# A change to a kernel

A Trainium2 kernel in raw Bass. Each change is traced through the code before it is run; then its result is given, and at the end why.

## The inputs

From the reference program:

~~~python
kernel_name = 'mk_xattn_ffn_d2_seqx_r8_34f4f8'
~~~

The reference program's inputs, by name, type and shape:

~~~text
x: float32 [64, 64, 256]
ctx_2048: float32 [64, 64, 256]
L0_xattn_w_in: float32 [192, 64]
L0_xattn_b_in: float32 [192]
L0_xattn_w_out: float32 [64, 64]
L0_xattn_b_out: float32 [64]
L0_xattn_w_ct: float32 [64, 64]
L0_xattn_b_ct: float32 [64]
L0_ffn_weight: float32 [256, 256]
L0_ffn_scale: float32 [256]
L1_xattn_Wq: float32 [64, 64]
L1_xattn_bq: float32 [64]
L1_xattn_Wk: float32 [64, 64]
L1_xattn_bk: float32 [64]
L1_xattn_Wv: float32 [64, 64]
L1_xattn_bv: float32 [64]
L1_xattn_Wo: float32 [64, 64]
L1_xattn_bo: float32 [64]
L1_ffn_w_up_q: int32 [1024, 256]
L1_ffn_w_up_scale: float32 [1024, 4]
L1_ffn_b_up: float32 [1024]
L1_ffn_w_up_lora_a: float32 [256, 16]
L1_ffn_w_up_lora_b: float32 [16, 1024]
L1_ffn_w_down_q: int32 [256, 1024]
L1_ffn_w_down_scale: float32 [256, 16]
L1_ffn_b_down: float32 [256]
L1_ffn_w_down_lora_a: float32 [1024, 16]
L1_ffn_w_down_lora_b: float32 [16, 256]
~~~

## The kernel

This version passes the check below. Parts that the changes do not touch are left out, as marked.

~~~python
import concourse.bass as bass
from concourse import mybir
from contextlib import ExitStack
BATCH = 64
CH = 64
T = 256
HEADS = 8
HD = CH // HEADS
BAND = 64
FF = 1024
RANK = 16
QBLOCK = 64
P = 128
PAIRS = BATCH // 2
HPP = 2 * HEADS
PARTS = 3
SPLIT_ROWS = PARTS * PARTS * HD
SHIFT_ROW = 96
LN_EPS = 1e-5
FFN_EPS = 1e-7
MAX_NORM = 0.99
OUTSIDE = -1.0e30
WIN = T // 2 + BAND
RING = 3
FFN_BLOCKS = 8
VALUES_AT = (3, 2)
X_CHUNKS = 4
EARLY = PAIRS // X_CHUNKS
FF0_RING = 4
FF0_LAG = (2, 2, 4)
FIRST_CHUNK, SECOND_CHUNK = 6, 16
SCORE_BANKS = 3
AHEAD = 3
V_STEP = 4 * 32 + HD + 1
MINUS_ONES = -(1.0 + 383 / 2 ** 16)
COPY_ROW = 72
def at(r, k, ring=RING):
    i, u = r
    t = u + k
    return (i + t // ring, t % ring)
def num(r, ring=RING):
    return r[0] * ring + r[1]
def active(r, ring=RING):
    return not isinstance(r[0], int) or 0 <= num(r, ring) < PAIRS
JOBS = {
# ... lines 46 to 48 left out
FIRST_FULL, LAST_FULL = 2, PAIRS - 1 - AHEAD
def job_order(layer, bank, name, pair):
    jobs = [j for j in JOBS[bank] if layer == 0 or j[0] != "mix"]
    place = [j[0] for j in jobs].index(name)
    r = at(pair, -jobs[place][1])
    if isinstance(r[0], int):
        if not active(pair):
            return None
        n = sum(0 <= q + d < PAIRS for q in range(-AHEAD, num(r)) for _, d in jobs)
        return n + sum(0 <= num(r) + d < PAIRS for _, d in jobs[:place])
    before = sum(0 <= q + d < PAIRS for q in range(-AHEAD, FIRST_FULL) for _, d in jobs)
    return num(r) * len(jobs) + (before - FIRST_FULL * len(jobs) + place)
def build(nc, a, out):
# ... lines 62 to 64 left out
    ALU = mybir.AluOpType
    ACT = mybir.ActivationFunctionType
    AX = mybir.AxisListType
# ... lines 68 to 71 left out
    with stack:
        def sb(name, shape, dt=fp32):
            return stack.enter_context(nc.sbuf_tensor(name, shape, dt))
        def sem(name):
            return stack.enter_context(nc.semaphore(name))
        X = sb("X", [P, PAIRS, T])
# ... lines 78 to 97 left out
        gain = sb("gain", [P, PAIRS])
# ... lines 99 to 101 left out
        V = sb("V", [P, RING, 2 * 4 * V_STEP])
# ... lines 103 to 117 left out
        band_raw = rot[:, :, :].rearrange("p a t -> p (a t)")[:, 0:2 * WIN]
        ff = sb("ff", [P, PAIRS, T])
        ff0_xT = [probs[:, n // 2, n % 2 * T:(n % 2 + 1) * T] for n in range(FF0_RING)]
        ff0_xn = [probs[:, 2 + n // 2, n % 2 * T:(n % 2 + 1) * T] for n in range(FF0_RING)]
        junk = probs[:, 4, :].rearrange("p (a t) -> p a t", a=2)
        xT = (Ks[:, 0:2, :, :].rearrange("p a h t -> p (a h t)").bitcast(fp32)[:, 0:4 * T * 2]
              .rearrange("p (a b t) -> p a b t", a=2, b=2))
        ffn_raw = ff[:, 0:PAIRS // 2, :].rearrange("p (n k) t -> p n (k t)", k=2).bitcast(i32)
        ffn_scaled = ff[:, PAIRS // 2:PAIRS, :].rearrange("p (n k) t -> p n (k t)", k=2)
        lora = probs[0:RANK, :, :].rearrange("p h t -> p (h t)")
        lora_in = lora[:, 0:T + FF]
# ... lines 129 to 131 left out
        bank = [stack.enter_context(nc.psum_tensor(f"bank{n}", [P, 512], fp32)) for n in range(8)]
# ... lines 133 to 151 left out
        x_vec = sem("x_vec")
        prep_ps = sem("prep_ps")
        prep_read = sem("prep_read")
        table_in = sem("table_in")
        dequant = sem("dequant")
        ffn_ready = sem("ffn_ready")
        ff0_scaled = sem("ff0_scaled")
        ln_vec = sem("ln_vec")
        ff_vec = sem("ff_vec")
        ln_var = sem("ln_var")
        ln_std = sem("ln_std")
        ln_ready = sem("ln_ready")
        L = []
        for l in range(2):
            L.append({n: sem(f"L{l}_{n}") for n in (
                "xn_ready", "side_in0", "side_in1", "side_in2", "A_filled", "A_read", "B_filled", "B_read", "q_high", "k_high",
                "q_mid", "k_mid", "q_parts", "k_parts", "turned", "rot_mul", "rot_sum", "q_in0", "q_in1", "q_in2", "k_in0", "k_in1", "k_in2",
                "stack_in0", "stack_in1", "stack_in2", "scored", "maxed", "max_step0", "max_step1", "max_parts0", "max_parts1", "max_in0", "max_in1", "shifted", "exped",
                "masked", "mask_step", "pv_done", "heads_out", "rcp_done", "mixed", "relued", "gated")})
        f_xn = sem("f_xn")
        f_xT = sem("f_xT")
        f_xTs = sem("f_xTs")
        f_mm = sem("f_mm")
        f_sq = sem("f_sq")
        f_keep = sem("f_keep")
        f_norm = sem("f_norm")
        f_root = sem("f_root")
        f_tanh = sem("f_tanh")
        f_step = sem("f_step")
        f_upd = sem("f_upd")
        g_xn = sem("g_xn")
        g_xT = sem("g_xT")
        g_xTs = sem("g_xTs")
        g_bias = sem("g_bias")
        g_up = sem("g_up")
        g_relu = sem("g_relu")
        g_down = sem("g_down")
        g_upd = sem("g_upd")
        SCALE = float(HD) ** -0.5
        win_of = [WIN, T]
        start_of = [lambda blk: blk * BAND, lambda blk: 0]
        STACK_IN = PARTS * 16
        HB = FF // P
        CONSTS = 2
        PREP_JOBS = {-4: range(0, 2), -3: range(2, 5), -2: range(5, 8)}
        PREP_BLOCKS = FFN_BLOCKS
        PREP_BANKS = bank[2:5]
        JOBS_A = len(JOBS["A"]) * PAIRS
        FF0_LOADS = 4
        NORM_STEPS = 6
        CHUNK = 4
        chunk_xn = [xn[:, 0, :], xn[:, 1, :], side[:, 0, :], side[:, 1, :]]
        def upper(part):
            return part.bitcast(bf16)[:, 1::2]
        def bank_of(pair, h):
            return score_bank[(HPP * pair[1] + h) % SCORE_BANKS]
        def iterations(e, body, extra=None, last=True, first=-AHEAD, loop_from=1):
            for n in range(first, loop_from * RING):
                body((n // RING, n % RING))
                if extra:
                    extra(n)
            with e.Fori(loop_from, (LAST_FULL + 1) // RING) as i:
                for u in range(RING):
                    body((i, u))
            for n in range((LAST_FULL + 1) // RING * RING, PAIRS + (1 if last else 0)):
                body((n // RING, n % RING))
                if extra:
                    extra(n)
        def ff0_steps(step, between):
            for n in range(PAIRS + max(FF0_LAG)):
                between(n)
                step((n // FF0_RING, n % FF0_RING))
        def early(n, heads=range(HPP)):
            return (n // RING, n % RING), heads
        def ff0_early(pair):
            return isinstance(pair[0], int) and num(pair, FF0_RING) < 2 * FF0_RING - FF0_LAG[0]
        def ff0_bank(pair):
            return bank[2 + (pair[1] % 2 if ff0_early(pair) else pair[1])]
        TAIL = ((PAIRS - 1) // RING, (PAIRS - 1) % RING)
        TAIL_NORM = PAIRS - CHUNK
        def wait_job(e, s, l, b, name, pair, what):
            n = job_order(l, b, name, pair)
            if n is not None:
                e.wait_ge(s[f"{b}_{what}"], n + 1)
        def wait_bank(e, s, l, b, name, pair):
            n = job_order(l, b, name, pair)
            if not (isinstance(n, int) and n == 0):
                e.wait_ge(s[f"{b}_read"], n)
        def wait_some(e, s, value):
            if not (isinstance(value, int) and value <= 0):
                e.wait_ge(s, value)
        def wait_apart(e, *waits):
            for w, v in waits:
                if v is not None and not (isinstance(v, int) and v <= 0):
                    e.wait_ge(w, v)
                    if not isinstance(v, int):
                        e.sem_inc(passed, 1)
        def job_wait(s, l, b, name, pair, what):
            n = job_order(l, b, name, pair)
            return s[f"{b}_{what}"], None if n is None else n + 1
        block = stack.enter_context(nc.Block())
        def sync_attention(e, l):
            s = L[l]
            q_stack, k_stack = Qs[:, :, :, :].tensor, Ks[:, :, :, :].tensor
            def load_side(pair):
                if not active(pair):
                    return
                if l == 0:
                    wait_apart(e, (s["gated"], num(pair) - RING + 1))
                else:
                    wait_apart(e, job_wait(s, l, "A", "v", at(pair, -RING), "filled"))
                e.dma_start(side[:, pair[1], :], ctx_dram[l][num(pair)]).then_inc(s[f"side_in{pair[1]}"], 16)
# ... lines 264 to 278 left out
            def replicate(pair):
                if not active(pair):
                    return
                u = pair[1]
                first = u * slot
                e.wait_ge(s[f"q_in{u}"], (pair[0] + 1) * PARTS * 16)
                for i in range(1, PARTS):
                    e.dma_start(Qs[i * n:(i + 1) * n, u, :, :], Qs[0:n, u, :, :]).then_inc(s[f"stack_in{u}"], 16)
                e.wait_ge(s[f"k_in{u}"], (pair[0] + 1) * PARTS * 16)
                e.dma_start(bass.AP(k_stack, first, [[row, SPLIT_ROWS], [1, slot]]),
                            bass.AP(k_stack, first + COPY_ROW * row, [[row, n], [0, PARTS], [1, slot]])
                            ).then_inc(s[f"stack_in{u}"], 16)
            def shift_rows(pair, half):
                if not active(pair):
                    return
                wait_job(e, s, l, *(("A", "max0"), ("B", "max1"))[half], pair, "read")
                e.dma_start(Qs[SHIFT_ROW:SHIFT_ROW + PARTS, pair[1], half * HEADS:(half + 1) * HEADS, :],
                            max_rows[:, half, :]).then_inc(s[f"max_in{half}"], 16)
            def load_ffn(r):
                if l == 0 and not isinstance(r[0], int) and r[1] == 0:
                    block = r[0] - 1
                    e.dma_start(ffn_raw[:, bass.ds(block, 1), :], a["ffn_q"][:, bass.ds(block, 1), :]).then_inc(ffn_in, 16)
                    e.dma_start(ffn_scaled[:, bass.ds(block, 1), :],
                                a["ffn_s"][:, bass.ds(block, 1), :]).then_inc(ffn_in, 16)
            def iteration(r):
                load_ffn(r)
                load_side(at(r, AHEAD + 1 if l else 0))
                lay_out(at(r, 2))
                shift_rows(r, 1)
                replicate(at(r, 2))
                shift_rows(at(r, 1), 0)
# ... lines 310 to 314 left out
            def load_x(c):
                e.dma_start(X[:, c * EARLY:(c + 1) * EARLY, :],
                            x_dram[:, c * EARLY:(c + 1) * EARLY, :]).then_inc(x_in[c], 16)
# ... lines 318 to 334 left out
        def tensor_attention(e, l, extra=None):
            s = L[l]
            w = att_w[l]
            WQ, WK, WV, WO = 0, 1, 2, 3
# ... lines 339 to 392 left out
            def project(b, name, pair, weight, source, wait):
                if not active(pair):
                    return
                wait()
                wait_bank(e, s, l, b, name, pair)
                nc.tensor.matmul(job_bank[b][:, 0:T], w[:, weight, :], source,
                                 start=True, stop=True).then_inc(s[f"{b}_filled"], 1)
            def cross_mix(pair):
                if not active(pair):
                    return
                wait_apart(e, (s["gated"], num(pair) + 1), (s["A_read"], job_order(l, "A", "mix", pair)))
                for here, there in ((slice(0, CH), slice(CH, P)), (slice(CH, P), slice(0, CH))):
                    last = nc.tensor.matmul(job_bank["A"][there, 0:T], w[here, 4, here], gated[here, :],
                                            start=True, stop=True)
                last.then_inc(s["A_filled"], 1)
            def project_out(pair):
                if not active(pair):
                    return
                wait_apart(e, job_wait(s, l, "B", "back", pair, "read"))
                for here in (slice(0, CH), slice(CH, P)) if l == 0 else (slice(0, P),):
                    last = nc.tensor.matmul(job_bank["B"][here, 0:T], w[here, WO, here], mixed_in[here, :],
                                            start=True, stop=True)
                last.then_inc(s["B_filled"], 1)
            def project_v(pair):
                if not active(pair):
                    return
                src = side if l else xn
                wait_bank(e, s, l, "A", "v", pair)
                for blk in range(2):
                    last = nc.tensor.matmul(job_bank["A"][:, blk * P:(blk + 1) * P],
                                            src[:, pair[1], blk * P:(blk + 1) * P], w[:, WV, :],
                                            start=True, stop=True)
                last.then_inc(s["A_filled"], 1)
            def turn_max(b, pair, half):
                if not active(pair):
                    return
                wait_apart(e, (s[f"{b}_read"], job_order(l, b, f"max{half}", pair)),
                        (s[f"max_parts{half}"], num(pair) + 1))
                nc.tensor.transpose(max_bank[b],
                                    upper(row_max[:, pair[1], half, :, :].rearrange("p n h -> p (n h)")),
                                    ident16[:, :]).then_inc(s[f"{b}_filled"], 1)
            def turn_heads(pair):
                if not active(pair):
                    return
                wait_bank(e, s, l, "A", "heads", pair)
                e.wait_ge(s["heads_out"], num(pair) + 1)
                for blk in range(2):
                    for seq in range(2):
                        last = nc.tensor.transpose(job_bank["A"][:, (2 * blk + seq) * P:(2 * blk + seq + 1) * P],
                                                   heads_sb[:, seq * T + blk * P:seq * T + (blk + 1) * P],
                                                   ident[:, :])
                last.then_inc(s["A_filled"], 1)
            def turn_back(pair):
                if not active(pair):
                    return
                wait_bank(e, s, l, "B", "back", pair)
                wait_job(e, s, l, "A", "heads", pair, "read")
                for blk in range(2):
                    last = nc.tensor.transpose(job_bank["B"][:, blk * P:(blk + 1) * P],
                                               normed[:, pair[1], blk, :, :].rearrange("p a c -> p (a c)"), ident[:, :])
                last.then_inc(s["B_filled"], 1)
            tail = {0: lambda: values_group(TAIL, 3), 2: lambda: turn_heads(TAIL), 4: lambda: turn_back(TAIL),
                    5: lambda: project_out(TAIL)}
            if l == 0:
                tail[6] = lambda: cross_mix(at(TAIL, -1))
                tail[8] = lambda: cross_mix(TAIL)
            def iteration(r, heads=range(HPP)):
                p1, p2, p3, m1 = at(r, 1), at(r, 2), at(r, AHEAD), at(r, -1)
                for h in heads:
                    if h == 3:
                        turn_max("B", r, 1)
                    if h == 1:
                        project("A", "q", p3, WQ, xn[:, p3[1], :],
                                lambda: e.wait_ge(s["xn_ready"], num(p3) + 1))
                    if h == 4 + l:
                        project("B", "k", p3, WK,
                                (side if l else xn)[:, p3[1], :],
                                lambda: l and e.wait_ge(s[f"side_in{p3[1]}"], (p3[0] + 1) * 16))
                    if h == 5:
                        turn_heads(m1)
                    if h == 8:
                        turn_back(m1)
                    if h == 8:
                        project_v(p2)
                    if h == 10:
                        project_out(m1)
                    if h == 10 and l == 0:
                        cross_mix(at(r, -2))
                    if h == 12:
                        turn_max("A", p1, 0)
                    score_head(p1, h)
                    shifted_head(r, h)
                    if h % 4 == VALUES_AT[l]:
                        values_group(m1 if h < 4 else r, (h // 4 - 1) % 4)
            def run(first):
                iterations(e, iteration, extra and (lambda n: extra(e, n)), last=False, first=first)
# ... lines 489 to 515 left out
        def _(e):
# ... lines 517 to 521 left out
            def ff0(pair):
# ... lines 523 to 532 left out
                if active(late, FF0_RING):
                    e.wait_ge(f_xTs, n + 1)
                    wait_some(e, f_keep, n - 1 if ff0_early(late) else n - FF0_RING + 1)
                    for blk in range(2):
                        last = nc.tensor.matmul(ff0_bank(late)[:, 0:T], ff0_xT[u][:, blk * P:(blk + 1) * P],
# ... lines 538 to 543 left out
            def between(n):
                if n in tail:
                    tail[n]()
                if n == 22:
                    iteration(*early(-3))
                if n == 27:
                    iteration(*early(-2, range(0, 6)))
                if n == 34:
                    iteration(*early(-2, range(6, HPP)))
# ... lines 553 to 556 left out
            def turn_chunk(c, cu):
                for j in range(CHUNK):
                    e.wait_ge(g_xn, c * CHUNK + j + 1)
                    if j == 0:
                        wait_some(e, g_xTs, 2 * c)
                    for blk in range(2):
                        last = nc.tensor.transpose(bank[blk][:, j * P:(j + 1) * P],
                                                   chunk_xn[j][:, blk * P:(blk + 1) * P], ident[:, :])
                    last.then_inc(g_xT, 1)
            def up_chunk(c, cu, beside={}):
                e.wait_ge(g_xTs, 2 * c + 2)
                for hb in range(HB):
                    if hb in beside:
                        beside[hb]()
                    wait_some(e, g_relu, HB * c + hb - 1)
                    for blk in range(2):
                        last = nc.tensor.matmul(bank[2 + hb % 2][:, :], up_w[:, blk, hb * P:(hb + 1) * P],
                                                xT[:, cu, blk, :], start=(blk == 0), stop=(blk == 1))
                    last.then_inc(g_up, 1)
            def down_chunk(c, cu):
                e.wait_ge(g_relu, HB * c + HB)
                for j in range(CHUNK):
                    wait_some(e, g_upd, CHUNK * c + j - 1)
                    for hb in range(HB):
                        last = nc.tensor.matmul(bank[4 + j % 2][:, 0:T],
                                                hidden[cu][:, hb, j * P:(j + 1) * P], down_w[:, hb, :],
                                                start=(hb == 0), stop=(hb == HB - 1))
                    last.then_inc(g_down, 1)
# ... lines 585 to 599 left out
            down_chunk(PAIRS // CHUNK - 1, 1)
        def scalar_attention(e, l, extra=None):
            s = L[l]
            b = att_b[l]
            win, start = win_of[l], start_of[l]
            def exp_head(pair, h):
                if not active(pair):
                    return
                n = num(pair) * HPP + h
                e.wait_ge(s["shifted"], n + 1)
                if h % 4 == 0:
                    wait_some(e, s["pv_done"], num(pair) * 4 + h // 4 - 1)
                nc.scalar.activation(probs[:, h % 8, 0:2 * win], exp_bank[h % 2][:, 0:2 * win], ACT.Exp,
                                     scale=SCALE).then_inc(s["exped"], 1)
            def high_part(bk, name, pair, parts, column):
# ... lines 615 to 622 left out
                else:
                    e.wait_ge(s["rot_sum"], num(pair) * 2 + (1 if name == "q" else 2))
                    rest = q_rest if name == "q" else k_rest
                    nc.scalar.activation(parts[:, u, 0, :], rest[:, u, :],
                                         ACT.Copy).then_inc(s[f"{name}_high"], 1)
            def turn_rows(bk, name, pair, n, column):
                if not active(pair):
                    return
                wait_job(e, s, l, bk, name, pair, "filled")
                wait_some(e, s["rot_sum"], num(pair) * 2 - 1 + n)
                half = P // 2
                for here, there in ((slice(0, half), slice(half, P)), (slice(half, P), slice(0, half))):
                    nc.scalar.activation(rot[here, 2 * n + 1, :], job_bank[bk][there, 0:T], ACT.Identity,
                                         bias=b[there, column:column + 1]).then_inc(s["turned"], 1)
            def values_out(pair):
                if not active(pair):
                    return
                wait_job(e, s, l, "A", "v", pair, "filled")
                wait_some(e, s["pv_done"], (num(pair) - RING + 1) * 4)
                wide = V[:, pair[1], :].rearrange("p (n c) -> p n c", c=V_STEP)[:, :, 0:4 * 32]
                nc.scalar.activation(wide.rearrange("p n (j c) -> p n j c", c=32)[:, :, :, 0:HD],
                                     job_bank["A"][:, 0:2 * P].rearrange("p (n j d) -> p n j d", j=4, d=HD),
                                     ACT.Copy).then_inc(s["A_read"], 1)
            def heads_out(pair):
                if not active(pair):
                    return
                e.wait_ge(s["pv_done"], num(pair) * 4 + 4)
                wait_job(e, s, l, "A", "heads", at(pair, -1), "filled")
                nc.scalar.activation(heads_sb[:, :], pv_bank[:, :],
                                     ACT.Copy).then_inc(s["heads_out"], 1)
            def max_out(bk, pair, half):
                if not active(pair):
                    return
                wait_job(e, s, l, bk, f"max{half}", pair, "filled")
                wait_some(e, s[f"max_in{half}"], num(pair) * 16)
                nc.scalar.activation(max_rows[:, half, :], max_bank[bk], ACT.Copy).then_inc(s[f"{bk}_read"], 1)
            def back_out(pair):
                if not active(pair):
                    return
                wait_job(e, s, l, "B", "back", pair, "filled")
                nc.scalar.activation(mixed_in[:, :], job_bank["B"][:, 0:T], ACT.Copy).then_inc(s["B_read"], 1)
            def relu(pair):
                if not active(pair):
                    return
                wait_job(e, s, l, "B", "out", pair, "filled")
                wait_some(e, s["gated"], num(pair))
                nc.scalar.activation(relu_out, job_bank["B"][:, 0:T], ACT.Relu,
                                     bias=out_bias[:, 0:1]).then_inc(s["B_read"], 1)
            tail = {1: lambda: heads_out(TAIL), 4: lambda: back_out(TAIL)}
            if l == 0:
                tail[6] = lambda: relu(TAIL)
            def iteration(r, heads=range(HPP)):
                p1, p2, p3, m1 = at(r, 1), at(r, 2), at(r, AHEAD), at(r, -1)
                for h in heads:
                    if h == 2 and l == 0:
                        high_part("A", "q", p3, Qp, 0)
                    if h == 2 and l == 1:
                        turn_rows("A", "q", p3, 0, 0)
                    if h == 3:
                        max_out("B", r, 1)
                    if h == VALUES_AT[l] + 1:
                        heads_out(m1)
                    if h == 4 and l == 0:
                        high_part("B", "k", p3, Kp, 1)
                    if h == 5 and l == 1:
                        turn_rows("B", "k", p3, 1, 1)
                    if h == 6 and l == 1:
                        high_part("A", "q", p3, Qp, 0)
                    if h == 8:
                        back_out(m1)
                    if h == 9 and l == 1:
                        high_part("B", "k", p3, Kp, 1)
                    if h == 8:
                        values_out(p2)
                    if h == 10 and l == 0:
                        relu(m1)
                    if h == 12:
                        max_out("A", p1, 0)
                    exp_head(r, h)
            def run(first, loop_from=1):
                iterations(e, iteration, extra and (lambda n: extra(e, n)), last=False, first=first,
                           loop_from=loop_from)
            return iteration, run, tail
        def scalar_sqrt(first, end):
            nc.scalar.activation(rstd[:, first:end], var[:, first:end], ACT.Sqrt).then_inc(ln_std, 1)
        def scalar_edges(e, n):
            if n == 1:
                e.wait_ge(ln_var, 6)
                scalar_sqrt(FIRST_CHUNK, SECOND_CHUNK)
            if n == 9:
                e.wait_ge(ln_var, 7)
                scalar_sqrt(SECOND_CHUNK, PAIRS)
            if n == TAIL_NORM + 1:
                e.wait_ge(ln_var, 8)
                scalar_sqrt(0, TAIL_NORM)
        def scalar_loads(e, n):
            if n == 2:
                e.dma_start(rope[:, :, :], a["rope"]).then_inc(rope_in, 16)
                e.dma_start(ff0_w[:, :, :], a["ff0_w"].rearrange("(b p) n -> p b n", p=P)).then_inc(ff0_in, 16)
                e.dma_start(ff0_scale[:, :], a["ff0_scale"].partition_broadcast(P)).then_inc(ff0_in, 16)
                e.dma_start(up_b[:, :], a["up_b"]).then_inc(ff0_in, 16)
                e.dma_start(down_b[:, :], a["down_b"].partition_broadcast(P)).then_inc(ff0_in, 16)
# ... lines 725 to 746 left out
        def _(e):
# ... lines 748 to 751 left out
            e.wait_ge(cleared_s, 1)
            nc.scalar.activation(gain[:, 0:1], gain[:, 0:1], ACT.Sqrt).then_inc(table_in, 1)
            e.wait_ge(cleared_k, 1)
            e.dma_start(Ks[SHIFT_ROW:SHIFT_ROW + PARTS, :, :, :].rearrange("p a h t -> p (a h t)")
# ... lines 756 to 775 left out
            def root(chunk, first, end):
                e.wait_ge(f_sq, end)
                nc.scalar.activation(tmp[:, 0, first:end], sumsq[:, first:end], ACT.Sqrt).then_inc(f_root, 1)
            def tanh(chunk, first, end):
                e.wait_ge(f_norm, chunk + 1)
                nc.scalar.activation(tmp[:, 2, first:end], tmp[:, 1, first:end], ACT.Tanh).then_inc(f_tanh, 1)
# ... lines 782 to 807 left out
            def turn_out(c, cu):
                e.wait_ge(g_xT, CHUNK * c + CHUNK)
                wait_some(e, g_up, HB * c - HB)
                for blk in range(2):
                    nc.scalar.activation(xT[:, cu, blk, :], bank[blk][:, :], ACT.Copy).then_inc(g_xTs, 1)
            def relu_chunk(c, cu, beside={}):
                wait_some(e, g_down, CHUNK * c - CHUNK)
                for hb in range(HB):
                    if hb in beside:
                        beside[hb]()
                    e.wait_ge(g_up, HB * c + hb + 1)
                    nc.scalar.activation(hidden[cu][:, hb, :], bank[2 + hb % 2][:, :], ACT.Relu,
                                         bias=up_b[:, hb:hb + 1]).then_inc(g_relu, 1)
# ... lines 821 to 831 left out
        def split_max(e, engine, s, l, pair, half):
            if not active(pair):
                return
            parts, step = row_max[:, pair[1], half, :, :], s[f"max_step{half}"]
            wait_apart(e, (s["maxed"], num(pair) * HPP + HEADS * (half + 1)))
            engine.tensor_tensor(parts[:, 1, :], parts[:, 0, :], upper(parts[:, 0, :]), ALU.subtract).then_inc(step, 1)
            wait_apart(e, (step, num(pair) + 1))
            engine.tensor_tensor(parts[:, 2, :], parts[:, 1, :], upper(parts[:, 1, :]),
                                 ALU.subtract).then_inc(s[f"max_parts{half}"], 1)
        def vector_stats(e, pair_value, signal=None):
            nc.vector.bn_stats(stats[:, pair_value, :], X[:, pair_value, :]).then_inc(signal or ln_vec, 1)
        def vector_var(e, first, end, vec, base):
            c = slice(first, end)
            e.wait_ge(vec, base)
            me, mo = stats[:, c, 1], stats[:, c, 4]
            nc.vector.tensor_tensor(tmp[:, 0, c], me, mo, ALU.add).then_inc(vec, 1)
            nc.vector.tensor_tensor(tmp[:, 1, c], me, mo, ALU.subtract).then_inc(vec, 1)
            nc.vector.tensor_tensor(tmp[:, 2, c], stats[:, c, 2], stats[:, c, 5], ALU.add).then_inc(vec, 1)
            e.wait_ge(vec, base + 3)
            nc.vector.tensor_scalar(mean[:, c], tmp[:, 0, c], 0.5, None, ALU.mult).then_inc(vec, 1)
            nc.vector.scalar_tensor_tensor(out=tmp[:, 3, c], in0=tmp[:, 1, c], scalar=0.25, in1=tmp[:, 1, c],
                                           op0=ALU.mult, op1=ALU.mult).then_inc(vec, 1)
            nc.vector.tensor_scalar(tmp[:, 2, c], tmp[:, 2, c], 1.0 / T, LN_EPS, ALU.mult,
                                    ALU.add).then_inc(vec, 1)
            e.wait_ge(vec, base + NORM_STEPS)
            nc.vector.tensor_tensor(var[:, c], tmp[:, 2, c], tmp[:, 3, c], ALU.add).then_inc(ln_var, 1)
        def vector_rstd(e, round_, first, end):
            e.wait_ge(ln_std, round_)
            nc.vector.reciprocal(rstd[:, first:end], rstd[:, first:end]).then_inc(ln_ready, 1)
            e.wait_ge(ln_ready, round_)
        def vector_norm(e, round_, first, end, vec, base):
            vector_var(e, first, end, vec, base)
            vector_rstd(e, round_, first, end)
        def vector_prepare(e, n):
            for c in {-3: (1,), -2: (2, 3)}.get(n, ()):
                e.wait_ge(x_in[c], 16)
                for pair in range(c * EARLY, (c + 1) * EARLY):
                    vector_stats(e, pair, x_vec)
            if n == TAIL_NORM + 1:
                vector_norm(e, 3, 0, TAIL_NORM, ln_vec, n - 1)
            if n == -2:
                vector_norm(e, 2, EARLY, PAIRS, x_vec, PAIRS + NORM_STEPS)
        def ff0_update(e, n):
            nc.vector.scalar_tensor_tensor(out=X[:, n, :], in0=ff[:, n, :], scalar=gain[:, n:n + 1],
                                           in1=X[:, n, :], op0=ALU.mult, op1=ALU.add).then_inc(f_upd, 1)
            e.wait_ge(f_upd, n + 1)
            vector_stats(e, n, ff_vec)
        def gain_norm(e, chunk, first, end):
            c = slice(first, end)
            e.wait_ge(f_root, chunk + 1)
            nc.vector.tensor_scalar(tmp[:, 1, c], tmp[:, 0, c], FFN_EPS, None, ALU.max).then_inc(f_norm, 1)
            e.wait_ge(f_norm, chunk + 1)
            nc.vector.tensor_scalar(tmp[:, 3, c], tmp[:, 1, c], FFN_EPS, None, ALU.add).then_inc(f_step, 1)
            e.wait_ge(f_step, 8 * chunk + 1)
            nc.vector.reciprocal(tmp[:, 3, c], tmp[:, 3, c]).then_inc(f_step, 1)
        def gain_clip(e, chunk, first, end):
            c, done = slice(first, end), 8 * chunk
            e.wait_ge(f_step, done + 2)
            e.wait_ge(f_tanh, chunk + 1)
            nc.vector.tensor_tensor(gain[:, c], tmp[:, 2, c], tmp[:, 3, c], ALU.mult).then_inc(f_step, 1)
            e.wait_ge(f_step, done + 3)
            nc.vector.tensor_tensor(tmp[:, 1, c], gain[:, c], tmp[:, 0, c], ALU.mult).then_inc(f_step, 1)
            e.wait_ge(f_step, done + 4)
            nc.vector.tensor_scalar(tmp[:, 1, c], tmp[:, 1, c], FFN_EPS, None, ALU.max).then_inc(f_step, 1)
            e.wait_ge(f_step, done + 5)
            nc.vector.reciprocal(tmp[:, 3, c], tmp[:, 1, c]).then_inc(f_step, 1)
            e.wait_ge(f_step, done + 6)
            nc.vector.tensor_scalar(tmp[:, 3, c], tmp[:, 3, c], MAX_NORM, 1.0, ALU.mult, ALU.min).then_inc(f_step, 1)
            e.wait_ge(f_step, done + 7)
            nc.vector.tensor_tensor(gain[:, c], gain[:, c], tmp[:, 3, c], ALU.mult).then_inc(f_step, 1)
            e.wait_ge(f_step, done + 8)
        def vector_within(e, n, h):
            if n == -1 and h == 2:
                gain_norm(e, 1, FIRST_CHUNK, PAIRS)
            if n == -1 and h == 6:
                gain_clip(e, 1, FIRST_CHUNK, PAIRS)
            if n in (0, 1) and h % 3 == 1 and h < 15:
                ff0_update(e, FIRST_CHUNK + 5 * n + h // 3)
            if n == 1 and h == 15:
                vector_var(e, FIRST_CHUNK, SECOND_CHUNK, ff_vec, SECOND_CHUNK + NORM_STEPS)
            if n == 2 and h == 1:
                vector_rstd(e, 6, FIRST_CHUNK, SECOND_CHUNK)
            if 2 <= n < 10 and h in (3, 11):
                ff0_update(e, SECOND_CHUNK + 2 * (n - 2) + h // 8)
            if n == 9 and h == 15:
                vector_var(e, SECOND_CHUNK, PAIRS, ff_vec, PAIRS + 2 * NORM_STEPS)
            if n == 10 and h == 1:
                vector_rstd(e, 7, SECOND_CHUNK, PAIRS)
        def vector_edges(e, n):
            if n == TAIL_NORM + 1:
                vector_norm(e, 8, 0, TAIL_NORM, ln_vec, PAIRS + 2 * NORM_STEPS + n)
        def vector_apply(pair_value, dst, signal):
            nc.vector.tensor_scalar(dst, X[:, pair_value, :], mean[:, bass.ds(pair_value, 1)],
                                    rstd[:, bass.ds(pair_value, 1)], ALU.subtract, ALU.mult).then_inc(signal, 1)
        def vector_attention(e, l, extra=None, within=None):
            s = L[l]
            b = att_b[l]
            win = win_of[l]
            def apply(pair):
                if not active(pair):
                    return
                if l == 0:
                    wait_job(e, s, l, "A", "v", at(pair, -RING), "filled")
                else:
                    wait_job(e, s, l, "A", "q", at(pair, -RING), "filled")
                vector_apply(num(pair), xn[:, pair[1], :], s["xn_ready"])
            def maximum(pair, h):
                if not active(pair):
                    return
                if h % HEADS == 0:
                    wait_job(e, s, l, *(("A", "max0"), ("B", "max1"))[h // HEADS], at(pair, -RING), "filled")
                e.wait_ge(s["scored"], num(pair) * HPP + h + 1)
                nc.vector.tensor_reduce(row_max[:, pair[1], h // HEADS, 0, h % HEADS * 2:h % HEADS * 2 + 2],
                                        bank_of(pair, h)[:, 0:2 * win].rearrange("p (b k) -> p b k", b=2),
                                        AX.X, ALU.max).then_inc(s["maxed"], 1)
            def rest_of(bk, name, pair, parts, rest, column):
                if not active(pair):
                    return
                e.wait_ge(s[f"{name}_high"], num(pair) + 1)
                wait_some(e, s[f"{name}_parts"], num(pair) - RING + 1)
                nc.vector.scalar_tensor_tensor(out=rest[:, pair[1], :], in0=job_bank[bk][:, 0:T],
                                               scalar=b[:, column:column + 1], in1=parts[:, pair[1], 0, :],
                                               op0=ALU.add, op1=ALU.subtract).then_inc(s[f"{bk}_read"], 1)
            def unpack(trip):
                e.wait_ge(ffn_in, trip * 32)
                here = bass.ds(trip - 1, 1)
                nc.vector.scalar_tensor_tensor(out=ffn_scaled[:, here, :], in0=ffn_raw[:, here, :], scalar=7.5,
                                               in1=ffn_scaled[:, here, :], op0=ALU.subtract,
                                               op1=ALU.mult).then_inc(dequant, 1)
            def rotate(bk, name, pair, n, column):
                if not active(pair):
                    return
                e.wait_ge(s["turned"], num(pair) * 4 + 2 * n + 2)
                wait_some(e, s["rot_sum"], num(pair) * 2 - 1 + n)
                nc.vector.scalar_tensor_tensor(out=rot[:, 2 * n, :], in0=job_bank[bk][:, 0:T],
                                               scalar=b[:, column:column + 1], in1=rope[:, 0, :],
                                               op0=ALU.add, op1=ALU.mult).then_inc(s[f"{bk}_read"], 1)
            def normalise(pair):
                if not active(pair):
# ... lines 971 to 977 left out
                nc.vector.tensor_tensor(
                    normed[:, pair[1], :, :, :].rearrange("p a b (j i d) -> p (a b j) i d", i=2, d=HD),
                    turned[:, :, :, 0:HD], rcp[:, :, :].unsqueeze(3).broadcast_to([P, HPP, 2, HD]),
                    ALU.mult).then_inc(s["A_read"], 1)
            def update(pair):
                if not active(pair):
                    return
                bk, last = ("A", "mix") if l == 0 else ("B", "out")
                wait_job(e, s, l, bk, last, pair, "filled")
                bias = b[:, 4:5] if l == 0 else out_bias[:, 1:2]
                nc.vector.scalar_tensor_tensor(out=X[:, num(pair), :], in0=job_bank[bk][:, 0:T], scalar=bias,
                                               in1=X[:, num(pair), :], op0=ALU.add,
                                               op1=ALU.add).then_inc(s[f"{bk}_read"], 1)
                wait_job(e, s, l, bk, last, pair, "read")
                vector_stats(e, num(pair))
            tail = {3: lambda: normalise(TAIL), 8: lambda: update(TAIL)}
            if l == 0:
                tail[6] = lambda: update(at(TAIL, -1))
            def iteration(r):
                p1, p3, m1 = at(r, 1), at(r, AHEAD), at(r, -1)
                for h in range(HPP):
                    if within and isinstance(r[0], int):
                        within(e, num(r), h)
                    if h == 5:
                        normalise(m1)
                    if h == 6:
                        apply(at(r, AHEAD + 1))
                    if h == (11, 10)[l]:
                        update(m1 if l else at(r, -2))
                    maximum(p1, h)
                    if h == 2 and l == 1:
                        rotate("A", "q", p3, 0, 0)
                    if h == 5 and l == 1:
                        rotate("B", "k", p3, 1, 1)
                    if h == 2 and l == 0:
                        rest_of("A", "q", p3, Qp, q_rest, 0)
                    if h == 4 and l == 0:
                        rest_of("B", "k", p3, Kp, k_rest, 1)
                    if l == 0 and h == 12 and r[1] == 1 and not isinstance(r[0], int):
                        unpack(r[0])
                    if l == 0 and h in (0, HEADS):
                        split_max(e, nc.vector, s, l, p1 if h else r, 1 - h // HEADS)
            def run(first, loop_from=1):
                iterations(e, iteration, extra and (lambda n: extra(e, n)), last=False, first=first,
                           loop_from=loop_from)
            return apply, iteration, run, tail
        @block.vector
        def _(e):
            nc.vector.memset(gain[:, 0:1], 1.0).then_inc(cleared_s, 1)
            nc.vector.memset(Ks[:, :, :, :].rearrange("p a h t -> p (a h t)").bitcast(i32), 0).then_inc(cleared_k, 1)
            e.wait_ge(x_in[0], 16)
# ... lines 1029 to 1035 left out
            def ff0(pair):
                n, u = num(pair, FF0_RING), pair[1]
                if active(pair, FF0_RING):
                    wait_some(e, f_xT, n - FF0_RING + 1)
                    vector_apply(n, ff0_xn[u], f_xn)
                late = at(pair, -FF0_LAG[2], FF0_RING)
                n, u = num(late, FF0_RING), late[1]
                if active(late, FF0_RING):
                    e.wait_ge(f_sq, n + 1)
                    nc.vector.tensor_copy(ff[:, n, :], ff0_bank(late)[:, 0:T]).then_inc(f_keep, 1)
            e.wait_ge(rope_in, 16)
            apply, iteration, run, next_tail = vector_attention(e, 1, vector_edges, vector_within)
# ... lines 1048 to 1074 left out
            def norm_chunk(c):
                for j in range(CHUNK):
                    wait_some(e, g_xT, (c - 1) * CHUNK + j + 1)
                    vector_apply(c * CHUNK + j, chunk_xn[j], g_xn)
            def update_chunk(c):
                for j in range(CHUNK):
                    e.wait_ge(g_down, c * CHUNK + j + 1)
                    e.wait_ge(g_bias, c * CHUNK + j + 1)
                    nc.vector.tensor_tensor(X[:, c * CHUNK + j, :], bank[4 + j % 2][:, 0:T],
                                            X[:, c * CHUNK + j, :], ALU.add).then_inc(g_upd, 1)
            norm_chunk(0)
            for step in tail.values():
# ... lines 1087 to 1094 left out
        def pool_attention(e, l, extra=None):
            s = L[l]
            def split(name, pair, parts, rest, mid, done):
                if not active(pair):
                    return
                u = pair[1]
                bk = "A" if name == "q" else "B"
                if l == 0:
                    wait_apart(e, job_wait(s, l, bk, name, pair, "read"))
                    n, total = num(pair), 1
                else:
                    e.wait_ge(s[f"{name}_high"], num(pair) + 1)
                    nc.gpsimd.tensor_tensor(rest[:, u, :], rest[:, u, :], parts[:, u, 0, :],
                                            ALU.subtract).then_inc(s[mid], 1)
                    wait_apart(e, (s[mid], num(pair) * 2 + 1))
                    n, total = num(pair), 2
                nc.gpsimd.tensor_scalar(parts[:, u, 1, :], rest[:, u, :], 1.0, None,
                                        ALU.mult).then_inc(s[mid], 1)
                e.wait_ge(s[mid], (n + 1) * total)
                nc.gpsimd.tensor_tensor(parts[:, u, 2, :], rest[:, u, :], parts[:, u, 1, :],
                                        ALU.subtract).then_inc(s[done], 1)
            def rot_sum(bk, name, pair, n, rest):
                if not active(pair):
                    return
                e.wait_ge(s["turned"], num(pair) * 4 + 2 * n + 2)
                nc.gpsimd.tensor_tensor(rot[:, 2 * n + 1, :], rot[:, 2 * n + 1, :], rope[:, 1, :],
                                        ALU.mult).then_inc(s["rot_mul"], 1)
                wait_job(e, s, l, bk, name, pair, "read")
                e.wait_ge(s["rot_mul"], num(pair) * 2 + n + 1)
                wait_some(e, s[f"{name}_parts"], num(pair) - RING + 1)
                nc.gpsimd.tensor_tensor(rest[:, pair[1], :], rot[:, 2 * n, :], rot[:, 2 * n + 1, :],
                                        ALU.add).then_inc(s["rot_sum"], 1)
            def mask_group(pair, g):
                if not active(pair):
                    return
                wait_apart(e, (s["exped"], num(pair) * HPP + 4 * g + 4))
                first = (g % 2) * 4
                half = P // 2
                def keep(blk, lo, width, base, sign):
                    part = probs[:, first:first + 4, blk * WIN + lo:blk * WIN + lo + width]
                    return nc.gpsimd.affine_select(out=part, in_=part, compare_op=ALU.is_ge, fill=0.0, base=base,
                                                   pattern=[[0, 4], [-sign, width]], channel_multiplier=sign)
                keep(0, 0, half, BAND, -1).then_inc(s["mask_step"], 1)
                keep(0, half, P, BAND - half, 1).then_inc(s["mask_step"], 1)
                keep(1, 0, P, BAND - (P - BAND), -1).then_inc(s["mask_step"], 1)
                wait_apart(e, (s["mask_step"], (num(pair) * 4 + g + 1) * 3))
                keep(1, P, half, P + BAND - BAND - P + 0, 1).then_inc(s["masked"], 1)
            def add_unpacked(trip):
                wait_apart(e, (dequant, trip))
                here = bass.ds(trip - 1, 1)
                nc.gpsimd.tensor_tensor(ffn_w[:, here, :], ffn_w[:, here, :], ffn_scaled[:, here, :],
                                        ALU.add).then_inc(ffn_ready, 1)
            def gate(pair):
                if not active(pair):
                    return
                wait_job(e, s, l, "B", "out", pair, "read")
                e.wait_ge(s[f"side_in{pair[1]}"], (pair[0] + 1) * 16)
                wait_job(e, s, l, "A", "mix", at(pair, -1), "filled")
                nc.gpsimd.tensor_tensor(gated, relu_out, side[:, pair[1], :],
                                        ALU.mult).then_inc(s["gated"], 1)
            def iteration(r):
                p1, p3, m1 = at(r, 1), at(r, AHEAD), at(r, -1)
                if l == 0:
                    mask_group(m1, 3)
                    mask_group(r, 0)
                    split("q", p3, Qp, q_rest, "q_mid", "q_parts")
                    mask_group(r, 1)
                    split("k", p3, Kp, k_rest, "k_mid", "k_parts")
                    gate(m1)
                    mask_group(r, 2)
                    if r[1] == 2 and not isinstance(r[0], int):
                        add_unpacked(r[0])
                else:
                    rot_sum("A", "q", p3, 0, q_rest)
                    rot_sum("B", "k", p3, 1, k_rest)
                    split("q", p3, Qp, q_rest, "q_mid", "q_parts")
                    split_max(e, nc.gpsimd, s, l, p1, 0)
                    split("k", p3, Kp, k_rest, "k_mid", "k_parts")
                    split_max(e, nc.gpsimd, s, l, p1, 1)
            iterations(e, iteration, extra and (lambda n: extra(e, n)), last=(l == 0))
        def pool_prepare(e, n):
            if n == PAIRS - 1:
                e.wait_ge(ff0_in, FF0_LOADS * 16)
                for blk in range(2):
                    nc.gpsimd.tensor_tensor(ff0_w[:, blk, :], ff0_w[:, blk, :], ff0_scale[:, :],
                                            ALU.mult).then_inc(ff0_scaled, 1)
        @block.gpsimd
        def _(e):
            nc.gpsimd.memset(Qs[:, :, :, :].rearrange("p a h t -> p (a h t)").bitcast(i32), 0).then_inc(cleared_q, 1)
            nc.gpsimd.memset(V[:, :, :], 0.0).then_inc(cleared_q, 1)
            e.wait_ge(cleared_q, 2)
            ones = V[:, :, :].rearrange("p a (n c) -> p (a n) c", c=V_STEP)[:, :, 0:4 * 32]
            nc.gpsimd.memset(ones.rearrange("p n (j c) -> p n j c", c=32)[:, :, :, HD:HD + 1], 1.0).then_inc(cleared_q, 1)
            pool_attention(e, 0, pool_prepare)
            e.wait_ge(rope_in, 16)
            pool_attention(e, 1)
            def add_bias(c):
                for j in range(CHUNK):
                    e.wait_ge(g_xn, c * CHUNK + j + 1)
                    nc.gpsimd.tensor_tensor(X[:, c * CHUNK + j, :], X[:, c * CHUNK + j, :], down_b[:, :],
                                            ALU.add).then_inc(g_bias, 1)
            with e.Fori(0, PAIRS // CHUNK) as c:
                add_bias(c)
def _bd(m):
    import numpy as np
    z = np.zeros_like(m)
    return np.block([[m, z], [z, m]])
def _layouts(i):
    import numpy as np
    f = {k: np.asarray(v) for k, v in i.items()}
# ... lines 1205 to 1214 left out
    inv = (1.0 / 10000.0 ** (np.arange(0, HD, 2, dtype=np.float32) / HD)).astype(np.float32)
    ang = np.arange(T, dtype=np.float32)[None, :] * np.concatenate([inv, inv])[:, None]
    sign = np.where(np.arange(HD) < HD // 2, -1.0, 1.0)[:, None]
    cs = np.stack([np.cos(ang), np.sin(ang) * sign], 1).astype(np.float32)
    rope = np.tile(np.repeat(cs, HEADS, axis=0), (2, 1, 1))
    q = np.arange(P)[:, None]
    k = np.arange(WIN)[None, :]
    band = np.concatenate([np.where(abs((q + b * P) - (k + b * BAND)) <= BAND, 0.0, OUTSIDE) for b in range(2)], 1)
    c = np.ascontiguousarray
    def spread(per_sequence):
        m = per_sequence.reshape(2, HD, HEADS, *per_sequence.shape[1:])
        return m.swapaxes(0, 1).reshape(P, *per_sequence.shape[1:])
    def blocks(m):
        return m.reshape(-1, P, m.shape[1]).swapaxes(0, 1).reshape(P, FFN_BLOCKS // 2, 512)
    w0 = [spread(_bd(w).T).T if n < 2 else _bd(w) for n, w in enumerate(w0)]
    w1 = [spread(_bd(w).T).T if n < 2 else _bd(w) for n, w in enumerate(w1)]
    b0 = [spread(np.tile(b, 2)) if n < 2 else np.tile(b, 2) for n, b in enumerate(b0)]
    b1 = [spread(np.tile(b, 2)) if n < 2 else np.tile(b, 2) for n, b in enumerate(b1)]
# ... lines 1233 to 1249 left out
def kernel(**inputs):
# ... lines 1251 to 1255 left out
    for name, value in _layouts(inputs).items():
        value = np.ascontiguousarray(value)
        arrays[f"in_{name}"] = value
        aps[name] = nc.dram_tensor(f"in_{name}", value.shape, mybir.dt.from_np(value.dtype),
                                   kind="ExternalInput").ap()
    out = nc.dram_tensor("out", (BATCH, CH, T), mybir.dt.float32, kind="ExternalOutput").ap()
# ... lines 1262 to 1265 left out
~~~

## The check

Each version is built for the chip and then run in the instruction-level simulator with its race detector on. The run must end, and the outputs must be finite and agree with the reference within bounds. A version can fail by a data race, a semaphore race, a deadlock, NaN or inf, wrong values, a read of memory that it has not written, or a refusal by the build. The simulator fills memory that was never written with NaN and refuses most reads of bytes that still belong to an earlier tile.

## Change 1, to the kernel above

~~~diff
--- before.py
+++ after.py
@@ -179,6 +179,7 @@
         f_tanh = sem("f_tanh")
         f_step = sem("f_step")
         f_upd = sem("f_upd")
+        late_upd = sem("late_upd")
         g_xn = sem("g_xn")
         g_xT = sem("g_xT")
         g_xTs = sem("g_xTs")
@@ -876,6 +877,9 @@
                                            in1=X[:, n, :], op0=ALU.mult, op1=ALU.add).then_inc(f_upd, 1)
             e.wait_ge(f_upd, n + 1)
             vector_stats(e, n, ff_vec)
+        def late_stats(e, n):
+            e.wait_ge(late_upd, 2 * (n - FIRST_CHUNK) + 2)
+            vector_stats(e, n, ff_vec)
         def gain_norm(e, chunk, first, end):
             c = slice(first, end)
             e.wait_ge(f_root, chunk + 1)
@@ -905,14 +909,16 @@
                 gain_norm(e, 1, FIRST_CHUNK, PAIRS)
             if n == -1 and h == 6:
                 gain_clip(e, 1, FIRST_CHUNK, PAIRS)
-            if n in (0, 1) and h % 3 == 1 and h < 15:
-                ff0_update(e, FIRST_CHUNK + 5 * n + h // 3)
+            if n == 0 and h in (5, 6, 14, 15):
+                late_stats(e, FIRST_CHUNK + (5, 6, 14, 15).index(h))
+            if n == 1 and h in (1, 5, 6, 13, 14, 15):
+                late_stats(e, FIRST_CHUNK + 4 + (1, 5, 6, 13, 14, 15).index(h))
             if n == 1 and h == 15:
                 vector_var(e, FIRST_CHUNK, SECOND_CHUNK, ff_vec, SECOND_CHUNK + NORM_STEPS)
             if n == 2 and h == 1:
                 vector_rstd(e, 6, FIRST_CHUNK, SECOND_CHUNK)
-            if 2 <= n < 10 and h in (3, 11):
-                ff0_update(e, SECOND_CHUNK + 2 * (n - 2) + h // 8)
+            if 2 <= n < 10 and h in (6, 14):
+                late_stats(e, SECOND_CHUNK + 2 * (n - 2) + h // 8)
             if n == 9 and h == 15:
                 vector_var(e, SECOND_CHUNK, PAIRS, ff_vec, PAIRS + 2 * NORM_STEPS)
             if n == 10 and h == 1:
@@ -1152,6 +1158,24 @@
                 wait_job(e, s, l, "A", "mix", at(pair, -1), "filled")
                 nc.gpsimd.tensor_tensor(gated, relu_out, side[:, pair[1], :],
                                         ALU.mult).then_inc(s["gated"], 1)
+            def late_update(n):
+                e.wait_ge(f_step, 8 * 2)
+                nc.gpsimd.tensor_scalar(ff[:, n, :], ff[:, n, :], gain[:, n:n + 1], None,
+                                        ALU.mult).then_inc(late_upd, 1)
+                wait_apart(e, (late_upd, 2 * (n - FIRST_CHUNK) + 1))
+                nc.gpsimd.tensor_tensor(X[:, n, :], X[:, n, :], ff[:, n, :], ALU.add).then_inc(late_upd, 1)
+            def late_updates(r, part):
+                n = num(r) if isinstance(r[0], int) else -1
+                if n == 0:
+                    steps = ((0, 1), (2, 3))[part]
+                elif n == 1:
+                    steps = ((4, 5, 6), (7, 8, 9))[part]
+                elif 2 <= n < 10:
+                    steps = (10 + 2 * (n - 2) + part,)
+                else:
+                    steps = ()
+                for step in steps:
+                    late_update(FIRST_CHUNK + step)
             def iteration(r):
                 p1, p3, m1 = at(r, 1), at(r, AHEAD), at(r, -1)
                 if l == 0:
@@ -1165,10 +1189,12 @@
                     if r[1] == 2 and not isinstance(r[0], int):
                         add_unpacked(r[0])
                 else:
+                    late_updates(r, 0)
                     rot_sum("A", "q", p3, 0, q_rest)
                     rot_sum("B", "k", p3, 1, k_rest)
                     split("q", p3, Qp, q_rest, "q_mid", "q_parts")
                     split_max(e, nc.gpsimd, s, l, p1, 0)
+                    late_updates(r, 1)
                     split("k", p3, Kp, k_rest, "k_mid", "k_parts")
                     split_max(e, nc.gpsimd, s, l, p1, 1)
             iterations(e, iteration, extra and (lambda n: extra(e, n)), last=(l == 0))
~~~

### Trace

1. Diff, hunk by hunk.
- New semaphore `late_upd`.
- New `late_stats(e, n)`: VectorE waits on `late_upd`, then runs `bn_stats` over `X[:, n, :]` and increments `ff_vec`.
- `vector_within`: `ff0_update` for pairs 6 to 31 goes, and with it the `f_upd` increments and waits for those pairs. `late_stats` takes its place at other `h` values.
- New `late_update` and `late_updates` in `pool_attention`: GpSimd scales `ff[:, n, :]` by `gain`, adds it into `X[:, n, :]`, and increments `late_upd` twice per pair.
- Pool's layer 1 `iteration`: `late_updates(r, 0)` goes first, and `late_updates(r, 1)` goes after the first `split_max`.

2. Are the new operands legal for GpSimd? `ff`, `X` and `gain` come from `sb(...)`, so they lie in SBUF and no PSUM operand appears. `gain[:, n:n + 1]` is a [P, 1] scalar. The partitions are 0 to 127 in all of them. Nothing here is refused.

3. Are `gain` and `ff` written before Pool reads them? The wait is `e.wait_ge(f_step, 8 * 2)`.
- `gain_norm` and `gain_clip` of chunk 1 start from `done = 8`. They raise `f_step` to 9, 10, then 11 through 16, and the increment to 16 rides on the last write of `gain[:, 6:32]`.
- `ff[:, n, :]` is written by VectorE's `tensor_copy` in `ff0`, with `f_keep`, earlier in VectorE's queue. The Trainium skill's PSUM page calls that queue strict FIFO.
- Some of the lines between these two are left out. What is printed places the copy before `n == -1` of layer 1.
- VectorE issues the last `f_step` increment at n = -1, h = 6. Pool asks for it at n = 0, so there is no circular wait.

4. Is the in-place pair on Pool ordered? For pair 6, the scale raises `late_upd` to 1, `wait_apart(e, (late_upd, 1))` follows, and the add raises it to 2. The values are Python ints, so `wait_apart` emits a plain wait. For pair 7 the values are 3 and 4. `late_stats(6)` waits for 2 and `late_stats(7)` for 4. Only Pool increments the semaphore, so each value has one meaning. The add precedes the stats read of the same pair.

5. Early trips, checked for a circular wait.
- n = 0, Pool part 0: steps 0 and 1, pairs 6 and 7, `late_upd` to 4. VectorE's h = 5 and h = 6 ask for 2 and 4. Part 0 stands at the head of Pool's iteration and depends only on `f_step` and on Pool's previous iteration.
- n = 0, part 1: pairs 8 and 9, `late_upd` to 8. It sits behind `split_max(p1, 0)`, which needs `maxed` for heads 0 to 7 of pair 1. VectorE issues those through h = 7, before asking for 6 and 8 at h = 14 and 15.
- n = 1, part 0: steps 4, 5, 6, to 14. VectorE asks for 10, 12 and 14 at h = 1, 5, 6. Part 1: steps 7, 8, 9, to 20. VectorE asks at h = 13, 14, 15 for 16, 18, 20, again after head 7.
- `ff_vec`: 6 early stats + 6 norm steps + 10 = 22, equal to `SECOND_CHUNK + NORM_STEPS`. At h = 15 the stats call precedes `vector_var`. This closes.
- n = 2: steps 10 and 11, pairs 16 and 17, `late_upd` to 24. VectorE asks for 22 at h = 6 and 24 at h = 14. This closes too.

6. Does Pool reach the steps for n = 3 to 9? The call that drives it is
`iterations(e, iteration, extra and (lambda n: extra(e, n)), last=(l == 0))`.
It gives no `loop_from`, so the default `loop_from=1` holds.
- Static part: `range(first, loop_from * RING)` = range(-3, 3), so n = -3 to 2 with int `r[0]`.
- Loop: `e.Fori(1, (LAST_FULL + 1) // RING)`. `LAST_FULL` = 32 - 1 - 3 = 28 and 29 // 3 = 9, so i runs from 1 to 8, which covers n = 3 to 26. Here `r[0]` is the loop register value.
- Static tail: n = 27 to 31.

`late_updates` begins `n = num(r) if isinstance(r[0], int) else -1`. Inside the `Fori`, n becomes -1 and `steps = ()`. In the tail n is at least 27, which also gives `()`. So Pool never emits steps 12 to 25, pairs 18 to 31, and `late_upd` ends at 24.

Is the loop value perhaps an int? The same code uses `not isinstance(r[0], int)` as its test for the loop body, in `add_unpacked` and `load_ffn`, and `active` returns True on it. It is not an int.

7. Does VectorE ask for those pairs? `vector_within` runs only when `isinstance(r[0], int)`. VectorE's `run(first, loop_from=1)` takes a `loop_from`, and the line that calls it for layer 1 is left out. The printed lines still fix it. Before the change, `2 <= n < 10` performed the updates of pairs 16 to 31, and `n == 9` and `n == 10` performed the third chunk's `vector_var` and `vector_rstd`. `scalar_edges` has an `n == 9` case for the matching square root. For these to run at all, n up to 10 must be static, so `loop_from` is at least 4 and the trips through n = 11 are unrolled. The diff leaves that call alone.

At n = 3, h = 6, VectorE runs `late_stats(e, 16 + 2 * 1 + 0)`, pair 18. Its wait is `late_upd >= 2 * (18 - 6) + 2` = 26. Pool's total is 24 and no other engine increments `late_upd`. VectorE stops here for ever.

8. What follows the stop: `maximum` of pair 4 from head 6 on never runs, so `maxed` stalls. Pool's `split_max` and the tensor queue's `turn_max` then wait behind it. The run does not end.

9. Could a race be met earlier? `X[:, 6..17, :]` is written by Pool after `f_step` 16. VectorE's earlier X accesses in `ff0` precede that increment, and its later ones (`late_stats`, then `apply` of pair 6 at n = 2, h = 6) come after the `late_upd` waits. `ff` has no printed user in layer 1 besides Pool. `f_upd` for pairs 0 to 5 still counts 1 to 6 if the left-out lines call `ff0_update` for them. No printed line waits on it for a higher value. No race turns up before the stop.

10. Weighing: the missing increments are fixed when the code is emitted and do not depend on the schedule. The expected failure is a hang at VectorE's wait for `late_upd >= 26` in iteration 3 of layer 1, with Pool having supplied 24.

Verdict before the run: it deadlocks (chance of passing: 3 in 100).

### Result

The version deadlocked.

~~~text
DeadlockException: Deadlock detected!
simulate(): machine quiescent with 16 timeline(s) still parked — deadlock:
  The program has branches, so an instruction said to be still to come may never run.
  Core 0: DVE is stuck at I-9945 (BNStats, kernel.py:843): late_upd (Sem229) is 24 and must be >= 26. Everything found on this core that adds to it has run; PL I-12055 (
~~~

## Trying a fix

Steps 6 and 7 found this: DVE's BNStats is `late_stats` of pair 18, whose wait needs 26 while Pool supplied 24. Pool must unroll n = 3 to 9 in layer 1 too; `loop_from=4` does that, keeping `late_updates` and its integer pair indices unchanged.

~~~diff
--- before.py
+++ after.py
@@ -1198,5 +1198,6 @@
                     split("k", p3, Kp, k_rest, "k_mid", "k_parts")
                     split_max(e, nc.gpsimd, s, l, p1, 1)
-            iterations(e, iteration, extra and (lambda n: extra(e, n)), last=(l == 0))
+            iterations(e, iteration, extra and (lambda n: extra(e, n)), last=(l == 0),
+                       loop_from=4 if l else 1)
         def pool_prepare(e, n):
             if n == PAIRS - 1:
~~~

Pool unrolls n = -3 to 11 in layer 1, then loops over i = 4 to 8. Steps 12 to 25 are emitted, and `late_upd` reaches 52, the value asked for pair 31. Each part uses the order that already passed at n = 2, so no new circular wait is expected. `ff_vec` reaches 44 before the last variance. The remaining risk is a race in left-out lines or in iterations that the hang hid. Chance of passing: 90 in 100.

The patched version passed the check.

The pass confirms that the `late_upd` waits are met and that no race was hidden in later iterations; the patched version was not run on a chip. The patch cures the fault with the whole change kept, and gives up only code size: nine more iterations are unrolled.

## Why change 1 failed

Every value that an engine waits for must be reached by increments that the supplying engine really emits. Here `late_updates` emits them only in trips where `isinstance(r[0], int)` holds on Pool, so Pool's static trips must cover each n from 0 to 9 at which VectorE calls `late_stats`. The rule comes from the code. Before the change `ff0_update` did the update and the stats on VectorE, so one unrolling served both. A chip would be harmed too: with no further increment in the program, VectorE would wait until the timeout (not run).

The trace in hindsight. The trace's forecast was right, and steps 6 and 7 decided it. Step 7 rested on a left-out call for VectorE's `loop_from` and inferred it from the `n == 9` and `n == 10` branches; the reported wait confirms that VectorE emits n = 3 statically. Steps 3 and 9 also lean on left-out lines for when `ff0` runs. The patched version keeps those accesses and met no race.

To carry over. When work guarded by `isinstance(r[0], int)` moves from one engine's iteration to another's, compare the two engines' `loop_from` and add up the increments that the static trips really emit against the largest value waited for.
